# Reordered start-up work across engines, and a transposed down-projection for the 64-row routed blocks

A Trainium2 kernel in raw Bass, reviewed for correctness before it was run.

## The reference

~~~python
import numpy as np
import jax
import jax.numpy as jnp
def _softmax(x, axis=-1):
    return jax.nn.softmax(x, axis=axis)
def _gelu(x):
    return jax.nn.gelu(x, approximate=True)
def _silu(x):
    return jax.nn.silu(x)
def _sigmoid(x):
    return jax.nn.sigmoid(x)
def _layernorm(x, axis=-1, eps=1e-05):
    m = jnp.mean(x, axis=axis, keepdims=True)
    v = jnp.var(x, axis=axis, keepdims=True)
    return (x - m) / jnp.sqrt(v + eps)
def _scatter_add(tgt, idx, src, axis=0):
    return tgt.at[idx].add(src)
def _segment_sum(src, seg, n):
    return jax.ops.segment_sum(src, seg, n)
kernel_name = 'mk_prb_d1_jaxref_r4_463ead'
def setup_inputs(seed: int=0):
    np.random.seed(seed)
    _w = jnp.asarray
    def _L0_attn_setup():
        import jax, jax.numpy as jnp
        import numpy as np
        B, S, D, DV = (1, 1024, 256, 256)
        key = jax.random.key(seed)
        kq, kk, kv, ks, kp = jax.random.split(key, 5)
        return {'q': jax.random.normal(kq, (B, S, D), dtype=jnp.float32), 'k': jax.random.normal(kk, (B, S, D), dtype=jnp.float32), 'v': jax.random.normal(kv, (B, S, DV), dtype=jnp.float32), 'scale_factor': jax.random.normal(ks, (1,), dtype=jnp.float32), 'dropout_p': jax.random.uniform(kp, (1,), dtype=jnp.float32)}
    _L0_attn_in = _L0_attn_setup()
    def _L0_ffn_setup():
        import jax, jax.numpy as jnp
        import numpy as np
        import math
        N_EMBD = 256
        HIDDEN = 4 * N_EMBD
        N_EXPERTS = 8
        TOP_K = 2
        B, T = (4, 512)
        def new_gelu(x):
            c = math.sqrt(2.0 / math.pi)
            return 0.5 * x * (1.0 + jnp.tanh(c * (x + 0.044715 * x * x * x)))
        def _moe_forward(x, Wfc_s, bfc_s, Wproj_s, bproj_s, Wr, Wfc, bfc, Wproj, bproj):
            Bb, Tt, C = x.shape
            xf = x.reshape(Bb * Tt, C)
            N = Bb * Tt
            shared = new_gelu(xf @ Wfc_s + bfc_s) @ Wproj_s + bproj_s
            logits = xf @ Wr
            probs = jax.nn.softmax(logits, axis=-1)
            topk_p, topk_i = jax.lax.top_k(probs, TOP_K)
            topk_p = topk_p / jnp.sum(topk_p, axis=-1, keepdims=True)
            gate = jnp.zeros((N, N_EXPERTS), dtype=xf.dtype)
            gate = gate.at[jnp.arange(N)[:, None], topk_i].add(topk_p)
            routed = jnp.zeros_like(xf)
            for e in range(N_EXPERTS):
                h = new_gelu(xf @ Wfc[e] + bfc[e]) @ Wproj[e] + bproj[e]
                routed = routed + h * gate[:, e:e + 1]
            return (shared + routed).reshape(Bb, Tt, C)
        key = jax.random.key(seed)
        ks = jax.random.split(key, 10)
        s = 0.02
        return {'x': jax.random.normal(ks[0], (B, T, N_EMBD), dtype=jnp.float32), 'Wfc_s': jax.random.normal(ks[1], (N_EMBD, HIDDEN), dtype=jnp.float32) * s, 'bfc_s': jnp.zeros((HIDDEN,), dtype=jnp.float32), 'Wproj_s': jax.random.normal(ks[2], (HIDDEN, N_EMBD), dtype=jnp.float32) * s, 'bproj_s': jnp.zeros((N_EMBD,), dtype=jnp.float32), 'Wr': jax.random.normal(ks[3], (N_EMBD, N_EXPERTS), dtype=jnp.float32) * s, 'Wfc': jax.random.normal(ks[4], (N_EXPERTS, N_EMBD, HIDDEN), dtype=jnp.float32) * s, 'bfc': jnp.zeros((N_EXPERTS, HIDDEN), dtype=jnp.float32), 'Wproj': jax.random.normal(ks[5], (N_EXPERTS, HIDDEN, N_EMBD), dtype=jnp.float32) * s, 'bproj': jnp.zeros((N_EXPERTS, N_EMBD), dtype=jnp.float32)}
    _L0_ffn_in = _L0_ffn_setup()
    _d = {'L0_attn_q': _L0_attn_in['q'], 'L0_attn_k': _L0_attn_in['k'], 'L0_attn_v': _L0_attn_in['v'], 'L0_attn_scale_factor': _L0_attn_in['scale_factor'], 'L0_attn_dropout_p': _L0_attn_in['dropout_p'], 'L0_ffn_Wfc_s': _L0_ffn_in['Wfc_s'], 'L0_ffn_bfc_s': _L0_ffn_in['bfc_s'], 'L0_ffn_Wproj_s': _L0_ffn_in['Wproj_s'], 'L0_ffn_bproj_s': _L0_ffn_in['bproj_s'], 'L0_ffn_Wr': _L0_ffn_in['Wr'], 'L0_ffn_Wfc': _L0_ffn_in['Wfc'], 'L0_ffn_bfc': _L0_ffn_in['bfc'], 'L0_ffn_Wproj': _L0_ffn_in['Wproj'], 'L0_ffn_bproj': _L0_ffn_in['bproj']}
    _x0 = _d['L0_attn_q']
    _d['L0_attn_q'] = jax.random.normal(jax.random.fold_in(jax.random.key(seed), 1), (8, 512, 256), dtype=_x0.dtype)
    del _x0
    return _d
def reference(L0_attn_q, L0_attn_k, L0_attn_v, L0_attn_scale_factor, L0_attn_dropout_p, L0_ffn_Wfc_s, L0_ffn_bfc_s, L0_ffn_Wproj_s, L0_ffn_bproj_s, L0_ffn_Wr, L0_ffn_Wfc, L0_ffn_bfc, L0_ffn_Wproj, L0_ffn_bproj):
    def _L0_attn_ref(q, k, v, scale_factor, dropout_p):
        import jax, jax.numpy as jnp
        import numpy as np
        B, S, D, DV = (1, 1024, 256, 256)
        b, s, d = q.shape
        step = s // 4
        scale = q[:, ::step].reshape(b, -1)
        qk = jnp.einsum('bsd,btd->bst', q, k)
        scaled_qk = qk * scale[:, None, :]
        softmax_qk = jax.nn.softmax(scaled_qk, axis=-1)
        return jnp.einsum('bst,btv->bsv', softmax_qk, v)
    def _L0_ffn_ref(x, Wfc_s, bfc_s, Wproj_s, bproj_s, Wr, Wfc, bfc, Wproj, bproj):
        import jax, jax.numpy as jnp
        import numpy as np
        import math
        N_EMBD = 256
        HIDDEN = 4 * N_EMBD
        N_EXPERTS = 8
        TOP_K = 2
        B, T = (4, 512)
        def new_gelu(x):
            c = math.sqrt(2.0 / math.pi)
            return 0.5 * x * (1.0 + jnp.tanh(c * (x + 0.044715 * x * x * x)))
        def _moe_forward(x, Wfc_s, bfc_s, Wproj_s, bproj_s, Wr, Wfc, bfc, Wproj, bproj):
            Bb, Tt, C = x.shape
            xf = x.reshape(Bb * Tt, C)
            N = Bb * Tt
            shared = new_gelu(xf @ Wfc_s + bfc_s) @ Wproj_s + bproj_s
            logits = xf @ Wr
            probs = jax.nn.softmax(logits, axis=-1)
            topk_p, topk_i = jax.lax.top_k(probs, TOP_K)
            topk_p = topk_p / jnp.sum(topk_p, axis=-1, keepdims=True)
            gate = jnp.zeros((N, N_EXPERTS), dtype=xf.dtype)
            gate = gate.at[jnp.arange(N)[:, None], topk_i].add(topk_p)
            routed = jnp.zeros_like(xf)
            for e in range(N_EXPERTS):
                h = new_gelu(xf @ Wfc[e] + bfc[e]) @ Wproj[e] + bproj[e]
                routed = routed + h * gate[:, e:e + 1]
            return (shared + routed).reshape(Bb, Tt, C)
        return _moe_forward(x, Wfc_s, bfc_s, Wproj_s, bproj_s, Wr, Wfc, bfc, Wproj, bproj)
    x = L0_attn_q
    xn = _layernorm(x, axis=-1)
    x = x + _L0_attn_ref(xn, L0_attn_k, L0_attn_v, L0_attn_scale_factor, L0_attn_dropout_p) + _L0_ffn_ref(xn, L0_ffn_Wfc_s, L0_ffn_bfc_s, L0_ffn_Wproj_s, L0_ffn_bproj_s, L0_ffn_Wr, L0_ffn_Wfc, L0_ffn_bfc, L0_ffn_Wproj, L0_ffn_bproj)
    return x
_drawn_inputs = setup_inputs
def setup_inputs(seed=0):
    import zlib
    import numpy as np
    out = dict(_drawn_inputs(seed))
    spreads = {'L0_ffn_bfc_s': (0.0, 0.305),
     'L0_ffn_bproj_s': (0.0, 0.1),
     'L0_ffn_bfc': (0.0, 0.444),
     'L0_ffn_bproj': (0.0, 0.1)}
    factors = {}
    for name, (base, spread) in spreads.items():
        noise = np.random.default_rng([zlib.crc32(name.encode()), seed]).standard_normal(out[name].shape)
        drawn = base * np.exp(spread * noise) if base else spread * noise
        out[name] = jnp.asarray(drawn.astype(out[name].dtype))
    for name, factor in factors.items():
        out[name] = (out[name] * factor).astype(out[name].dtype)
    return out
~~~

## The kernel before

This version passed the check below.

Parts that the change does not touch are left out, as marked.

~~~python
from contextlib import ExitStack, contextmanager
import concourse.bass as bass
from concourse import mybir
TOKENS, D = 4096, 256
BATCH, QLEN, KEYS = 8, 512, 1024
HID, EXPERTS, TOP = 1024, 8, 2
P = 128
TILE = 256
SUB = TILE // P
DC = D // P
HC = HID // P
BANKS = 4
SHARED = TOKENS // TILE
UNIT = 64
UNIT_SHIFT = 6
UNITS = (TOKENS * TOP + EXPERTS * (UNIT - 1)) // UNIT
HALVES, QUARTERS = EXPERTS, EXPERTS - 1
FULLS = (UNITS - 2 * HALVES - QUARTERS) // 4
SMALL = HALVES + QUARTERS
ROUTED = FULLS + SMALL
Q0, MIXED = 2 * HALVES, 2 * SMALL
KINDS = ((0, 0, FULLS, TILE), (1, FULLS, FULLS + HALVES, P), (2, FULLS + HALVES, ROUTED, UNIT))
CAP = TOKENS + P
SPARE = EXPERTS * CAP
QT = TOKENS // P
KC = KEYS // P
KH = KC // 2
WS = 256.0
EPS = 1e-5
ROW = 2 * D
ROWX = ROW + 4
QUADS = 4
QW = ROW // QUADS
NA = 8
R0 = NA
S3 = NA + ROUTED
GATHERS = 4
WARM = 31
X_LOADS = ((0, 1), (1, 1), (2, 2), (4, 4), (8, 4), (12, 4))
# ... lines 40 to 43 left out
def moe_attention_block(nc, q, k, v, wfc_s, bfc_s, wproj_s, bproj_s, wr, wfc, bfc, wproj, bproj, out):
    f32, f16 = mybir.dt.float32, mybir.dt.float16
    i32, u32 = mybir.dt.int32, mybir.dt.uint32
    ALU = mybir.AluOpType
    ACT = mybir.ActivationFunctionType
    AX = mybir.AxisListType.X
# ... lines 50 to 58 left out
    def dram(name, shape, dt):
        return nc.dram_tensor(name, shape, dt, kind="Internal").ap()
# ... lines 61 to 68 left out
    with ctx:
        def sb(name, shape, dt):
            return ctx.enter_context(nc.sbuf_tensor(name, shape, dt))
        def sem(name):
            return ctx.enter_context(nc.semaphore(name))
# ... lines 74 to 152 left out
        v_split = sb("v_split", [P, 2, KC, D], f16)
        scale_b = sb2("scale_b", [P, KEYS], f32)
        prob = sb2("prob", [P, KEYS], f32)
        row_max = sb2("row_max", [P, 1], f32)
        neg_max = sb2("neg_max", [P, 1], f32)
        row_sum = sb2("row_sum", [P, 1], f32)
        inv_sum = sb2("inv_sum", [P, 1], f32)
        p_t = sb2("p_t", [P, 2, KC, P], f16)
        gap_exp = sb("gap_exp", [P, QT], f32)
        gates = sb("gates", [P, QT, TOP], f32)
        y_rows = sb("y_rows", [P, GATHERS, TOP, D], f32)
        y_sb = [t[:, 0:SUB * D].rearrange("p (a d) -> p a d", a=SUB) for t in prob]
        x_quad = [t[:, :, :].rearrange("p a n -> p (a n)")[:, 0:SUB * ROW].rearrange("p (t n) -> p t n", n=QW)
                  for t in x_split[0:2]]
        k_quad = [t[:, :].bitcast(f16).rearrange("p (t n) -> p t n", n=QW) for t in prob]
        w_fc = w_split
        w_pj = [t[:, :].bitcast(f16) for t in w_stage]
        k_split = [t[:, :, :, :].rearrange("p h c n -> p (h c n)").rearrange("p (c n) -> p c n", c=KH) for t in p_t]
        stages = [t[:, :] for t in w_stage] + [y_rows[:, :, :, :].rearrange("p g k d -> p (g k d)"),
                                               h32[:, :, :].rearrange("p c n -> p (c n)")]
        splits = [t[:, :] for t in w_split] + [t[:, :, :, :].rearrange("p h c n -> p (h c n)") for t in h_split]
        v_stage = y_rows[:, :, :, :].rearrange("p g k d -> p (g k) d")
        ps_h = ctx.enter_context(nc.psum_tensor("ps_h", [P, BANKS * 512], f32))
        ps_v = ctx.enter_context(nc.psum_tensor("ps_v", [P, 1024], f32))
        ps_t = ctx.enter_context(nc.psum_tensor("ps_t", [P, 1024], f32))
# ... lines 178 to 236 left out
        s_to = sem("s_to")
        s_row_tail = sem("s_row_tail")
        s_bias_e = sem("s_bias_e")
        s_wsc = sem("s_wsc")
        s_whi = sem("s_whi")
        s_wlo = sem("s_wlo")
        s_mm1 = sem("s_mm1")
        s_gelu = sem("s_gelu")
        s_hhi = sem("s_hhi")
        s_hlo = sem("s_hlo")
        s_mm2 = sem("s_mm2")
        s_ev = sem("s_ev")
        s_kv_hi = sem("s_kv_hi")
        s_kv_lo = sem("s_kv_lo")
        s_k_out = sem2("s_k_out")
        s_k_in = sem2("s_k_in")
        s_k_t = sem("s_k_t")
        s_gexp = sem("s_gexp")
        s_gate = sem("s_gate")
        s_tr2 = sem("s_tr2")
        s_xt2 = sem("s_xt2")
        s_qk = sem("s_qk")
        s_mul = sem("s_mul")
        s_nm = sem("s_nm")
        s_exp = sem("s_exp")
# ... lines 262 to 268 left out
        LNA, RA, RB, TABLE = 5, 9, 6, 50
        CONSTS = 19
        COUNT_READ, PAD_ROWS = 5, 6
        def chain(eng, s, start):
            at = [start]
            def settle():
                wait_ge(eng, s, at[0])
            def link(ins, wait=False):
                ins.then_inc(s, 1)
                at[0] = at[0] + 1
                if wait:
                    settle()
            return link, settle
# ... lines 282 to 284 left out
        @contextmanager
        def pairs(eng, first, end):
            with eng.Fori(0, (end - first) // 2) as m:
                yield eng.snap(m * 2 + first)
# ... lines 289 to 292 left out
        JOBS = 2 * EXPERTS
        SLOW = 10
# ... lines 295 to 300 left out
        LATE = list(range(NA * SUB, QT)) + list(range(NA * SUB))
        SUMS = (range(0, 5), range(5, 10), range(10, 15), range(15, 20), range(20, 24), range(24, 28), range(28, 32), ())
# ... lines 303 to 314 left out
        HH = HID // 2
# ... lines 316 to 319 left out
        def _(sp):
# ... lines 321 to 525 left out
            LAST = ROUTED - 1
# ... lines 527 to 569 left out
        def _(pool):
            g = nc.gpsimd
            g.memset(ident_h[:, :], 0.0).then_inc(s_iota, 1)
            g.memset(ident_f[:, :], 0.0).then_inc(s_iota, 1)
            g.memset(before[:, :], 1.0).then_inc(s_iota, 1)
            wait_ge(pool, s_iota, 3)
            for t in (ident_h, ident_f):
                g.affine_select(out=t[:, :], in_=t[:, :], compare_op=ALU.not_equal, fill=1.0, base=0,
# ... lines 578 to 598 left out
            g.memset(ends[:, :, :], 0.0).then_inc(s_const, 1)
            wait_ge(pool, s_const, CONSTS)
            def inv_std(i):
                par = i % 2
                wait_ge(pool, s_lna, (i + 1) * LNA)
                g.tensor_tensor(rstd[par][:, :], var_eps[par][:, :], neg_half[:, :], ALU.pow).then_inc(s_rstd, 1)
            def split_w_lo(m, piece):
                src, dst = stages[(m - 2) % 4], splits[(m - 2) % 4]
                if piece == 0:
                    wait_ge(pool, s_whi, m)
                at = piece * 1024
                g.tensor_tensor(dst[:, 2048 + at:3072 + at], src[:, at:at + 1024], dst[:, at:at + 1024],
                                ALU.subtract).then_inc(s_wlo, 1)
            def row_ends(i):
                wait_ge(pool, s_rb, (i + 1) * RB)
                for a in range(SUB):
                    end = x_split[i % 3][:, a, ROW:].bitcast(f32)
                    g.tensor_copy(end[:, 0:1], exp_all[:, (i * SUB + a) * TOP:(i * SUB + a) * TOP + 1]).then_inc(s_row_tail, 1)
                    g.tensor_copy(end[:, 1:2], token_2[:, i * SUB + a:i * SUB + a + 1]).then_inc(s_row_tail, 1)
                wait_ge(pool, s_row_tail, 2 * SUB * (i + 1))
            def send_rows(i, subs=range(SUB)):
                par = i % 2
                for a in subs:
                    for kk in range(TOP):
                        c = a * TOP + kk
                        g.indirect_dma_start(slots_x, bass.IndirectOffsetOnAxis(ap=pos_i[par][:, c:c + 1], axis=0),
                                             x_split[i % 3][:, a, :], None).then_inc(s_scat[par], 16)
            def scatter(i):
                row_ends(i)
                send_rows(i)
            inv_std(0)
            wait_ge(pool, s_bpj_in, 32)
            g.tensor_tensor(b_both[:, 0:D], b_both[:, 0:D], b_pj_s[:, :], ALU.add).then_inc(s_bias, 1)
            inv_std(1)
            row_ends(0)
            send_rows(0, (0,))
            inv_std(2)
            send_rows(0, (1,))
            for i in range(2, NA):
                inv_std(i + 1)
                scatter(i - 1)
            for u in range(QT):
                k, phase = u // 3, u % 3
                i = NA + 1 + k
                if phase == 0 and i < SHARED:
                    inv_std(i)
                if u == 0:
                    scatter(NA - 1)
                for n in range(JOBS):
                    for half in range(2):
                        if u == lo_slot(n, half):
                            wait_ge(pool, s_fin, u - 1)
                            split_w_lo(n + 2, half)
                if phase == 2 and i - 1 < SHARED:
                    scatter(i - 1)
            def scatter_y(j, par, n=TILE, mixed=False, first=False):
                wait_ge(pool, s_to, j + 1)
                wait_ge(pool, s_ev, 2 * (R0 + j) + 2)
                p = min(n, P)
                for a in range(n // p):
                    if not first or a:
                        wait_ge(pool, s_y_out, scattered(j, par, mixed) + 16 * a)
                    g.indirect_dma_start(tokens_y, bass.IndirectOffsetOnAxis(ap=to_i[par][0:p, a:a + 1], axis=0),
                                         y_sb[par][0:p, a, :], None).then_inc(s_y_out, 16)
            scatter_y(0, 0, mixed=True, first=True)
            scatter_y(1, 1, P, mixed=True)
# ... lines 665 to 675 left out
        def _(act):
            def scale_w(m):
                src = stages[(m - 2) % 4]
                act.wait_ge(s_w_in[(m - 2) % 4], 16 * ((m - 2) // 4 + 1))
                nc.scalar.mul(src, src, WS).then_inc(s_wsc, 1)
            def split_w_hi(m):
                n = m - 2
                src, dst = stages[n % 4], splits[n % 4]
                act.wait_ge(s_wsc, m - 1)
                if n in (2, 3):
                    act.wait_ge(s_mm2, 2 * NA)
                if n >= 4:
                    act.wait_ge(s_w_out[n % 4], 16 * (n // 4))
                nc.scalar.copy(dst[:, 0:2048], src).then_inc(s_whi, 1)
            def split_x_hi(i):
                par = i % 2
                if i >= 3:
                    act.wait_ge(s_scat[1 - par], 64 * ((i - 3) // 2 + 1))
                    act.wait_ge(s_tr, i - 2)
                act.wait_ge(s_xn, 2 * i + 2)
                nc.scalar.copy(x_half(i, 0), by_chunk(xn[par])).then_inc(s_hl, 1)
            def load_quads(j, par, n):
                act.wait_ge(s_xt2, j - 1)
                act.nop(nofuse=True)
                r = act.value_load(tab_x[0:1, ds(j, 1)], min_val=0, max_val=SPARE)
                for qd in range(QUADS // 2, QUADS):
                    src = slots_x[ds(r, n), qd * QW:(qd + 1) * QW].rearrange("(b t) f -> t b f", t=32)
                    act.dma_start(x_quad[par][qd * 32:(qd + 1) * 32, 0:n // 32, :], src).then_inc(s_xs_in[par], 16)
            def gelu(t, par, bias, first=False, n=TILE, banks=range(BANKS)):
                for b in banks:
                    act.wait_ge(s_mm1, BANKS * t + b + 1)
                    if not first:
                        act.wait_ge(s_hlo, BANKS * (t - 1) + b + 1)
                    for half in range(2):
                        hc = 2 * b + half
                        ins = nc.scalar.activation(h32[:, hc, 0:n], ps_h[:, hc * TILE:hc * TILE + n],
                                                   ACT.Gelu_apprx_tanh, bias=bias[:, hc:hc + 1], scale=1.0 / WS)
                    ins.then_inc(s_gelu, 1)
                    if b == 0 and not (isinstance(t, int) and t < 2):
                        act.wait_ge(s_mm2, 2 * (t - 1))
                    act.wait_ge(s_gelu, BANKS * t + b + 1)
                    nc.scalar.copy(h_split[par][:, 0, 2 * b:2 * b + 2, 0:n], h32[:, 2 * b:2 * b + 2, 0:n]).then_inc(s_hhi, 1)
            b_s = b_t[:, EXPERTS * HC:EXPERTS * HC + HC]
            act.wait_ge(s_const, CONSTS)
            nc.scalar.activation(gap_exp[:, 0:SUB], neg_half[:, :], ACT.Gelu_apprx_tanh).then_inc(s_warm, 1)
            for a in range(SUB):
                act.wait_ge(s_xn, a + 1)
                nc.scalar.copy(x_half(0, 0)[:, a], by_chunk(xn[0])[:, a]).then_inc(s_x0_hi, 1)
            for h in range(2):
                act.wait_ge(s_w0_in[h], 16)
                nc.scalar.mul(half_cols(w_shared[0], h), half_cols(w_stage[0], h), WS).then_inc(s_w0_hi[h], 1)
                if h == 0:
                    act.wait_ge(s_tr, 1)
                    nc.scalar.copy(x_t[:, 0, :, :], tr16[:, :].rearrange("p (c n) -> p c n", n=TILE)).then_inc(s_xt, 1)
            act.wait_ge(s_bt_tr, 1)
            nc.scalar.copy(b_t[:, :], bt_ps).then_inc(s_bt, 1)
            act.wait_ge(s_bt, 1)
            gelu(0, 0, b_s, first=True, banks=(0,))
            act.wait_ge(s_wproj_in, 16)
            nc.scalar.mul(w_shared[1][:, 0:1024], w_stage[1][:, 0:1024], WS).then_inc(s_w1_hi, 1)
            split_x_hi(1)
            gelu(0, 0, b_s, first=True, banks=(1,))
            act.wait_ge(s_tr, 2)
            nc.scalar.copy(x_t[:, 1, :, :], tr16[:, :].rearrange("p (c n) -> p c n", n=TILE)).then_inc(s_xt, 1)
            gelu(0, 0, b_s, first=True, banks=(2, 3))
            nc.scalar.mul(w_shared[1][:, 1024:2048], w_stage[1][:, 1024:2048], WS).then_inc(s_whi, 1)
            for i in range(1, NA):
                gelu(i, i % 2, b_s, banks=(0, 1))
                split_x_hi(i + 1)
                gelu(i, i % 2, b_s, banks=(2, 3))
                if i == 2:
                    act.wait_ge(s_kv_in[0], 32)
                    for h in range(2):
                        nc.scalar.copy(k_half(h, 0), k_rowwise(h)).then_inc(s_kv_hi, 1)
                if i == 4:
                    act.wait_ge(s_kv_in[1], 16)
                    nc.scalar.copy(v_split[:, 0, :, :], v_stage).then_inc(s_kv_hi, 1)
            def exp(u):
                par = u % 2
# ... lines 755 to 759 left out
            def p_hi(u):
                par = u % 2
                for kk in range(2):
# ... lines 763 to 765 left out
                    nc.scalar.copy(p_t[par][:, 0, 4 * kk:4 * kk + 4, :],
                                   ps_t[:, kk * 512:(kk + 1) * 512].rearrange("p (c n) -> p c n", n=P)).then_inc(s_phi, 1)
            def step2(j, par, n=TILE, following=None):
                if following is not None:
                    load_quads(j + 2, par, following)
# ... lines 771 to 774 left out
            for u in range(QT):
# ... lines 776 to 790 left out
                if u == 24:
                    act.wait_ge(s_ra, RA * SHARED)
                    act.wait_ge(s_warm, 1)
                    nc.scalar.activation(gap_exp[:, :], gap_all[:, :], ACT.Exp, scale=1.0 / WS).then_inc(s_gexp, 1)
            gelu(R0, 0, b_fc[0], banks=(2, 3))
            load_quads(2, 0, TILE)
# ... lines 797 to 816 left out
        def _(dve):
# ... lines 818 to 873 left out
            def split_x_lo(i):
                par = i % 2
                wait_ge(dve, s_hl, 2 * i - 1)
                ve.tensor_tensor(x_half(i, 1), by_chunk(xn[par]), x_half(i, 0), ALU.subtract).then_inc(s_hl, 1)
            def slots_first(r, bank=misc):
                rpar = r % 2
                rb, _ = chain(dve, s_rb, r * RB)
# ... lines 881 to 884 left out
                rb(ve.tensor_tensor(slot_of[:, :, :], rk_ps(bank).rearrange("p (a e) -> p a e", a=SUB),
                                    region[:, :].unsqueeze(1).to_broadcast([P, SUB, EXPERTS]), ALU.add))
            def slots_rest(r):
                rpar = r % 2
                rb, rb_settle = chain(dve, s_rb, r * RB + 2)
# ... lines 890 to 897 left out
                rb(ve.tensor_copy(pos_i[rpar][:, :], pos_r))
            def front_b(norm=None, split=None, route=None, bank=misc):
                if norm is not None:
                    normalize(norm)
# ... lines 902 to 905 left out
                if route is not None:
                    slots_rest(route)
            def split_h(t, par, n=TILE, banks=range(BANKS)):
                for b in banks:
                    dve.wait_ge(s_hhi, BANKS * t + b + 1)
                    ve.tensor_tensor(h_split[par][:, 1, 2 * b:2 * b + 2, 0:n], h32[:, 2 * b:2 * b + 2, 0:n],
                                     h_split[par][:, 0, 2 * b:2 * b + 2, 0:n], ALU.subtract).then_inc(s_hlo, 1)
            def evict_shared(i, t, part=None):
                for a in range(SUB) if part is None else (part,):
                    u = i * SUB + a
                    dve.wait_ge(s_mm2, 2 * t + a + 1)
                    ve.scalar_tensor_tensor(out=acc[:, u, :], in0=ps_y[a][:, :], scalar=1.0 / WS,
                                            in1=acc[:, u, :], op0=ALU.mult, op1=ALU.add).then_inc(s_ev, 1)
            front_a(stat=0)
            normalize(0)
# ... lines 921 to 924 left out
            def split_w0_lo(h):
                dve.wait_ge(s_w0_hi[h], 1)
                ve.scalar_tensor_tensor(out=half_cols(w_shared[0], h, 2048), in0=half_cols(w_stage[0], h), scalar=WS,
                                        in1=half_cols(w_shared[0], h), op0=ALU.mult, op1=ALU.subtract
                                        ).then_inc(s_w0_lo[h], 1)
            def split_w1_lo(piece):
                dve.wait_ge(s_whi if piece else s_w1_hi, 1)
                at = piece * 1024
                ve.scalar_tensor_tensor(out=w_shared[1][:, 2048 + at:3072 + at], in0=w_stage[1][:, at:at + 1024], scalar=WS,
                                        in1=w_shared[1][:, at:at + 1024], op0=ALU.mult, op1=ALU.subtract
                                        ).then_inc(s_wlo, 1)
            split_w0_lo(0)
            front_a(stat=1)
            split_w0_lo(1)
            dve.wait_ge(s_wr_in, 16)
            link, _ = chain(dve, s_wr, 0)
            link(ve.tensor_scalar(wr32[:, :, :], wr32[:, :, :], WS, None, ALU.mult), wait=True)
            link(ve.tensor_copy(wr_s[:, :, 0:EXPERTS], wr32[:, :, :]), wait=True)
            link(ve.tensor_tensor(wr_s[:, :, EXPERTS:], wr32[:, :, :], wr_s[:, :, 0:EXPERTS], ALU.subtract))
            ve.memset(mask_sum[:, :], 0.0).then_inc(s_msum0, 1)
            normalize(1)
            split_w1_lo(0)
            dve.wait_ge(s_const, CONSTS)
            dve.wait_ge(s_msum0, 1)
            split_x_lo(1)
            front_a(route=0)
            front_b(route=0)
            split_h(0, 0)
            def split_key_lo(h):
                dve.wait_ge(s_kv_hi, 1 + h)
                ve.tensor_tensor(k_half(h, 1), k_rowwise(h), k_half(h, 0), ALU.subtract).then_inc(s_kv_lo, 1)
            def split_value_lo():
                dve.wait_ge(s_kv_hi, 3)
                ve.tensor_tensor(v_split[:, 1, :, :], v_stage, v_split[:, 0, :, :], ALU.subtract).then_inc(s_kv_lo, 1)
            def turn_keys(m):
                h, at = m // 2, 8 * (m % 2)
                dve.wait_ge(s_k_in[h], 16 * QUADS)
                ve.transpose(k_t[:, :, m * TILE:(m + 1) * TILE].rearrange("p c (b t) -> p b c t", t=32),
                             k_quad[h][:, at:at + 8, :].rearrange("p b (r c) -> p b c r", r=32)).then_inc(s_k_t, 1)
            for i in range(1, NA):
                front_a(stat=i + 1, route=i)
                split_h(i, i % 2, banks=(0,))
                front_b(norm=i + 1)
                split_h(i, i % 2, banks=(1,))
                front_b(split=i + 1)
                if i == 1:
                    split_w1_lo(1)
                split_h(i, i % 2, banks=(2,))
                slots_first(i)
                copy_xt(i + 1)
                split_h(i, i % 2, banks=(3,))
                evict_shared(i - 1, i - 1, part=0)
                slots_rest(i)
                evict_shared(i - 1, i - 1, part=1)
                if i in (2, 3):
                    split_key_lo(i - 2)
                if i in (4, 5):
                    turn_keys(i - 4)
                if i in (5, 6):
                    turn_keys(i - 3)
            def scale_scores(u):
# ... lines 986 to 995 left out
                dve.wait_ge(s_mul, u + 1)
                ve.tensor_scalar(neg_max[par][:, :], row_max[par][:, :], -1.0, None, ALU.mult).then_inc(s_nm, 1)
            def p_lo(u):
                par = u % 2
# ... lines 1000 to 1003 left out
                for kk in range(2):
                    dve.wait_ge(s_phi, 2 * u + kk + 1)
                    ve.tensor_tensor(p_t[par][:, 1, 4 * kk:4 * kk + 4, :],
                                     ps_t[:, kk * 512:(kk + 1) * 512].rearrange("p (c n) -> p c n", n=P),
                                     p_t[par][:, 0, 4 * kk:4 * kk + 4, :], ALU.subtract).then_inc(s_plo, 1)
            def finish(u):
                par = u % 2
                dve.wait_ge(s_inv, u + 1)
                dve.wait_ge(s_pv, u + 1)
                ve.scalar_tensor_tensor(out=acc[:, u, :], in0=ps_y[par][:, :], scalar=inv_sum[par][:, 0:1],
                                        in1=acc[:, u, :], op0=ALU.mult, op1=ALU.add).then_inc(s_fin, 1)
            split_value_lo()
            scale_scores(0)
# ... lines 1017 to 1028 left out
            def tables(u):
# ... lines 1030 to 1085 left out
                if u == 26:
# ... lines 1087 to 1090 left out
                    settle()
                    link(ve.tensor_reduce(step_r[:, :], past_up[:, :, :], AX, ALU.add), wait=True)
                    link(ve.tensor_tensor(step_r[:, :], step_r[:, :], step_b[:, :], ALU.add), wait=True)
                    in_order(tab_x, step_r, SPARE)
                if u == 28:
                    dve.wait_ge(s_gexp, 1)
                    glink(ve.tensor_scalar(gates[:, :, 0], gap_exp[:, :], 1.0, None, ALU.add), wait=True)
                    glink(ve.reciprocal(gates[:, :, 0], gates[:, :, 0]), wait=True)
                    glink(ve.tensor_tensor(gates[:, :, 1], gap_exp[:, :], gates[:, :, 0], ALU.mult))
            def turn_slots(j, par, n=TILE):
                dve.wait_ge(s_xs_in[par], nth(j, par, 16 * QUADS))
                if not (isinstance(j, int) and j < 2):
                    dve.wait_ge(s_mm1, BANKS * (R0 + j - 1))
                ve.transpose(x_t[:, par, :, 0:n].rearrange("p c (b t) -> p b c t", t=32),
                             x_quad[par][:, 0:n // 32, :].rearrange("p b (r c) -> p b c r", r=32)).then_inc(s_xt2, 1)
# ... lines 1106 to 1134 left out
            split_h(R0, 0, banks=(2, 3))
            def evict(t, par, bias, subs=SUB, first=False):
                for a in range(subs):
                    dve.wait_ge(s_mm2, 2 * t + a + 3 - subs)
                    ve.scalar_tensor_tensor(out=y_sb[par][:, a, :], in0=ps_y[a][:, :], scalar=1.0 / WS,
                                            in1=bias[:, 0:D], op0=ALU.mult, op1=ALU.add).then_inc(s_ev, SUB // subs)
            def rows_of(j, par, n=TILE, mixed=False):
                p = min(n, P)
                dve.wait_ge(s_bpjx_in[par], nth(j, par))
                dve.wait_ge(s_tail[par], nth(j, par))
                if not (isinstance(j, int) and j < 2):
                    dve.wait_ge(s_y_out, scattered(j - 1, 1 - par, mixed))
                ve.scalar_tensor_tensor(out=to_i[par][0:p, 0:n // p], in0=tail[par][0:p, 0:n // p, 0],
                                        scalar=b_pj[par][0:p, D:D + 1], in1=tail[par][0:p, 0:n // p, 1],
                                        op0=ALU.not_equal, op1=ALU.add).then_inc(s_to, 1)
            def evict2(j, par, n=TILE):
                evict(R0 + j, par, b_pj[par], SUB if n == TILE else 1, first=isinstance(j, int) and j < 2)
            def body2(j, par, prev=TILE, this=TILE, following=TILE, mixed=True):
                split_h(R0 + j, par, this, banks=(0, 1, 2))
                turn_slots(j + 1, 1 - par, n=following)
                split_h(R0 + j, par, this, banks=(3,))
                rows_of(j - 1, 1 - par, prev, mixed)
                evict2(j - 1, 1 - par, prev)
            body2(1, 1, this=P)
            body2(2, 0, prev=P, following=P)
            with pairs(dve, 3, Q0 - 1) as j:
                body2(j, 1, this=P)
                body2(j + 1, 0, prev=P, following=P)
            body2(Q0 - 1, 1, this=P)
            body2(Q0, 0, prev=P, following=UNIT)
            with pairs(dve, Q0 + 1, MIXED - 1) as j:
                body2(j, 1, this=UNIT)
                body2(j + 1, 0, prev=UNIT, following=UNIT)
# ... lines 1168 to 1179 left out
            def add_routed(p):
# ... lines 1181 to 1184 left out
                for kk in range(TOP):
                    if kk:
                        dve.wait_ge(s_gated, 2 * p + 1)
                    ve.scalar_tensor_tensor(out=acc[:, u, :], in0=y_rows[:, n, kk, :], scalar=gates[:, u, kk:kk + 1],
                                            in1=acc[:, u, :], op0=ALU.mult, op1=ALU.add).then_inc(s_gated, 1)
            for i in range(NA, SHARED):
                t = S3 + i - NA
# ... lines 1192 to 1194 left out
                else:
                    if i > NA + 1:
                        dve.wait_ge(s_gated, TOP * SUMS[i - NA - 1][0])
                    evict_shared(i - 1, t - 1)
                    dve.wait_ge(s_ev, 2 * t)
                    for p in SUMS[i - NA - 1]:
                        add_routed(p)
# ... lines 1202 to 1204 left out
        def _(pe):
            mm = nc.tensor.matmul
            TERMS = ((0, 0), (0, 1), (1, 0))
# ... lines 1208 to 1253 left out
            def up_banks(t, x, w, banks, cols=TILE):
                wv = w[:, :].rearrange("p (h c n) -> p h c n", h=2, c=DC)
                for b in banks:
# ... lines 1257 to 1260 left out
                    for hc in (2 * b, 2 * b + 1):
                        n = 0
                        for wl, xl in TERMS:
                            for c in range(DC):
                                ins = mm(ps_h[:, hc * TILE:hc * TILE + cols], wv[:, wl, c, hc * P:(hc + 1) * P],
                                         x[:, xl * DC + c, 0:cols], start=n == 0, stop=n == 3 * DC - 1)
                                n += 1
                    ins.then_inc(s_mm1, 1)
            def up_shared(i, t, banks=range(BANKS)):
                pe.wait_ge(s_xt, i + 1)
                up_banks(t, x_t[:, i, :, :], w_shared[0], banks)
            def down(t, par, w, subs=range(SUB), each=1):
                pe.wait_ge(s_hlo, BANKS * (t + 1))
                wv = w[:, :].rearrange("p (h c n) -> p h c n", h=2, c=HC)
                for a in subs:
                    if isinstance(t, int) and t == R0:
                        pe.wait_ge(s_fin, QT - 1 + a)
                    elif not (isinstance(t, int) and t == 0):
                        pe.wait_ge(s_ev, 2 * (t - 1) + a + 1)
                    n = 0
                    for wl, xl in TERMS:
                        for c in range(HC):
                            ins = mm(ps_y[a][:, :], h_split[par][:, xl, c, a * P:(a + 1) * P], wv[:, wl, c, :],
                                     start=n == 0, stop=n == 3 * HC - 1)
                            n += 1
                    ins.then_inc(s_mm2, each)
            pe.wait_ge(s_const, CONSTS)
            for n in range(WARM):
                mm(ps_v[:, 0:P], ident_h[:, :], ident_h[:, :], start=True, stop=True)
            for a in range(SUB):
                pe.wait_ge(s_x0_lo, a + 1)
                ins = transpose_quads(x_split[0], subs=(a,))
            ins.then_inc(s_tr, 1)
            pe.wait_ge(s_bias_in, 32)
            nb = EXPERTS * HC + HC
            nc.tensor.transpose(bt_ps, b_rows[:, :], ident_f[0:nb, 0:nb]).then_inc(s_bt_tr, 1)
            def keep_busy(count):
                for n in range(count):
                    mm(ps_v[:, 0:P], ident_h[:, :], ident_h[:, :], start=True, stop=True)
            def up_first():
# ... lines 1301 to 1303 left out
                for hc in range(2):
                    n = 0
                    for wl, xl in TERMS:
                        if wl and hc == 0:
                            pe.wait_ge(s_w0_lo[0], 1)
                        for c in range(DC):
                            ins = mm(ps_h[:, hc * TILE:(hc + 1) * TILE], wv[:, wl, c, hc * P:(hc + 1) * P],
                                     x_t[:, 0, xl * DC + c, :], start=n == 0, stop=n == 3 * DC - 1)
                            n += 1
                ins.then_inc(s_mm1, 1)
            up_first()
            up_shared(0, 0, (1,))
            pe.wait_ge(s_w0_lo[1], 1)
            up_shared(0, 0, (2,))
            pe.wait_ge(s_wr, 3)
            pe.wait_ge(s_bt, 1)
            router(0)
            up_shared(0, 0, (3,))
            tr1(1)
            keep_busy(18)
            rank(0)
            up_shared(1, 1, (0,))
            router(1)
            def down_first(a, terms):
                wv = w_shared[1][:, :].rearrange("p (h c n) -> p h c n", h=2, c=HC)
                pe.wait_ge(s_hlo, BANKS)
                for n in terms:
                    wl, xl = TERMS[n]
                    for c in range(HC):
                        ins = mm(ps_y[a][:, :], h_split[0][:, xl, c, a * P:(a + 1) * P], wv[:, wl, c, :],
                                 start=n == 0 and c == 0, stop=n == 2 and c == HC - 1)
                return ins
            up_shared(1, 1, (1, 2, 3))
            pe.wait_ge(s_whi, 1)
            down_first(0, (0, 1))
            rank(1)
# ... lines 1340 to 1342 left out
            for a in range(SUB):
                down_first(a, (2,)).then_inc(s_mm2, 1)
            router(2)
            for i in range(2, NA):
# ... lines 1347 to 1353 left out
            def scores(u):
# ... lines 1355 to 1358 left out
                else:
                    pe.wait_ge(s_k_t, KC // 2)
                    pe.wait_ge(s_gelu, BANKS * (NA - 1) + 2 * par + 2)
                for half in range(2):
                    n = 0
                    for kl, ql in TERMS:
                        for c in range(DC):
# ... lines 1366 to 1368 left out
                            n += 1
                ins.then_inc(s_qk, 1)
            def transpose_probs(u):
                pe.wait_ge(s_exp, u + 1)
# ... lines 1373 to 1375 left out
                for kk in range(2):
                    if u:
                        pe.wait_ge(s_plo, 2 * (u - 1) + kk + 1)
                    for c in range(4 * kk, 4 * kk + 4):
                        ins = nc.tensor.transpose(ps_t[:, c * P:(c + 1) * P], prob[u % 2][:, c * P:(c + 1) * P], ident_f[:, :])
                    ins.then_inc(s_pt, 1)
            def side_read(u):
                k, phase = u // 3, u % 3
# ... lines 1384 to 1392 left out
            def side_work(u):
# ... lines 1394 to 1396 left out
                if phase < 2 and i - 1 < SHARED:
                    if u < 2:
                        pe.wait_ge(s_ev, 2 * NA)
                    else:
                        pe.wait_ge(s_fin, u - 1)
# ... lines 1402 to 1409 left out
            def values(u):
                par = u % 2
                if u < 2:
                    pe.wait_ge(s_kv_lo, 3)
                    pe.wait_ge(s_ev, 2 * NA)
                else:
                    pe.wait_ge(s_fin, u - 1)
                side_read(u)
                n = 0
                for kk in range(2):
                    pe.wait_ge(s_plo, 2 * u + kk + 1)
                    for vl, pl in TERMS:
                        for c in range(4 * kk, 4 * kk + 4):
                            ins = mm(ps_y[par][:, :], p_t[par][:, pl, c, :], v_split[:, vl, c, :],
                                     start=n == 0, stop=n == 3 * KC - 1)
                            n += 1
                ins.then_inc(s_pv, 1)
            def up2(j, par, n=TILE, banks=range(BANKS)):
                pe.wait_ge(s_xt2, j + 1)
                pe.wait_ge(s_wfc_in[par], nth(j, par))
                up_banks(R0 + j, x_t[:, par, :, :], w_fc[par], banks, cols=n)
            def down2(j, par, n=TILE):
                pe.wait_ge(s_wpj_in[par], nth(j, par))
                if n == TILE:
                    down(R0 + j, par, w_pj[par])
                else:
                    down(R0 + j, par, w_pj[par], subs=(0,), each=SUB)
            scores(0)
            down(NA - 1, (NA - 1) % 2, w_shared[1], (0,))
            scores(1)
            down(NA - 1, (NA - 1) % 2, w_shared[1], (1,))
            for u in range(QT):
                transpose_probs(u)
                if u + 2 < QT:
                    scores(u + 2)
                else:
                    up2(0, 0, banks=(0, 1) if u == QT - 2 else (2, 3))
                side_work(u)
                if u:
                    values(u - 1)
            def body2(j, par, prev=TILE, this=TILE):
                up2(j, par, this)
                down2(j - 1, 1 - par, prev)
            values(QT - 1)
            with pairs(pe, 1, Q0 + 1) as j:
                body2(j, 1, this=P)
                body2(j + 1, 0, prev=P)
            with pairs(pe, Q0 + 1, MIXED + 1) as j:
                body2(j, 1, this=UNIT)
                body2(j + 1, 0, prev=UNIT)
            with pairs(pe, MIXED + 1, ROUTED) as j:
                body2(j, 1)
                body2(j + 1, 0)
            for i in range(NA, SHARED):
                t = S3 + i - NA
                up_shared(i, t)
                if i == NA:
                    down2(ROUTED - 1, 0)
                else:
                    down(t - 1, (t - 1) % 2, w_shared[1])
            down(S3 + SHARED - 1 - NA, (S3 + SHARED - 1 - NA) % 2, w_shared[1])
_INS = ["L0_attn_q", "L0_attn_k", "L0_attn_v", "L0_ffn_Wfc_s", "L0_ffn_bfc_s", "L0_ffn_Wproj_s", "L0_ffn_bproj_s",
        "L0_ffn_Wr", "L0_ffn_Wfc", "L0_ffn_bfc", "L0_ffn_Wproj", "L0_ffn_bproj"]
_OUTS = [((8, 512, 256), "float32")]
def kernel(**inputs):
# ... lines 1475 to 1480 left out
    for name in _INS:
        a = _np.ascontiguousarray(inputs[name])
        arrays[f"in_{name}_dram"] = a
        args.append(nc.dram_tensor(f"in_{name}_dram", a.shape, _mybir.dt.from_np(a.dtype), kind="ExternalInput").ap())
    for n, (shape, dtype) in enumerate(_OUTS):
        dt = _mybir.dt.from_np(_np.dtype(dtype))
        args.append(nc.dram_tensor(f"out_{n}_dram", shape, dt, kind="ExternalOutput").ap())
# ... lines 1488 to 1491 left out
~~~

## The change

The change shortens the start-up phase. The router-weight split moves from the vector engine to ScalarE and GpSimd, and the first two shared tiles are re-interleaved so that the tensor engine gets its operands sooner. For the seven 64-row routed blocks, the second matmul now uses the projection weights as the stationary operand and streams only 64 token columns. The transposed result is scaled into spare columns of `prob[1]`, turned back by two PE transposes one block later, and given its bias on the way to `y_sb`.

~~~diff
--- before.py
+++ after.py
@@ -161,8 +161,9 @@
         gap_exp = sb("gap_exp", [P, QT], f32)
         gates = sb("gates", [P, QT, TOP], f32)
         y_rows = sb("y_rows", [P, GATHERS, TOP, D], f32)
         y_sb = [t[:, 0:SUB * D].rearrange("p (a d) -> p a d", a=SUB) for t in prob]
+        y_turned = prob[1][:, SUB * D:SUB * D + DC * UNIT]
         x_quad = [t[:, :, :].rearrange("p a n -> p (a n)")[:, 0:SUB * ROW].rearrange("p (t n) -> p t n", n=QW)
                   for t in x_split[0:2]]
         k_quad = [t[:, :].bitcast(f16).rearrange("p (t n) -> p t n", n=QW) for t in prob]
         w_fc = w_split
@@ -245,8 +246,9 @@
         s_hhi = sem("s_hhi")
         s_hlo = sem("s_hlo")
         s_mm2 = sem("s_mm2")
         s_ev = sem("s_ev")
+        s_back = sem("s_back")
         s_kv_hi = sem("s_kv_hi")
         s_kv_lo = sem("s_kv_lo")
         s_k_out = sem2("s_k_out")
         s_k_in = sem2("s_k_in")
@@ -626,15 +628,16 @@
             def scatter(i):
                 row_ends(i)
                 send_rows(i)
             inv_std(0)
+            inv_std(1)
+            wait_ge(pool, s_wr, 2)
+            g.tensor_tensor(wr_s[:, :, EXPERTS:], wr32[:, :, :], wr_s[:, :, 0:EXPERTS], ALU.subtract).then_inc(s_wr, 1)
             wait_ge(pool, s_bpj_in, 32)
             g.tensor_tensor(b_both[:, 0:D], b_both[:, 0:D], b_pj_s[:, :], ALU.add).then_inc(s_bias, 1)
-            inv_std(1)
             row_ends(0)
-            send_rows(0, (0,))
             inv_std(2)
-            send_rows(0, (1,))
+            send_rows(0)
             for i in range(2, NA):
                 inv_std(i + 1)
                 scatter(i - 1)
             for u in range(QT):
@@ -728,18 +731,21 @@
                     act.wait_ge(s_tr, 1)
                     nc.scalar.copy(x_t[:, 0, :, :], tr16[:, :].rearrange("p (c n) -> p c n", n=TILE)).then_inc(s_xt, 1)
             act.wait_ge(s_bt_tr, 1)
             nc.scalar.copy(b_t[:, :], bt_ps).then_inc(s_bt, 1)
+            act.wait_ge(s_wr_in, 16)
+            nc.scalar.mul(wr32[:, :, :], wr32[:, :, :], WS).then_inc(s_wr, 1)
+            act.wait_ge(s_wr, 1)
+            nc.scalar.copy(wr_s[:, :, 0:EXPERTS], wr32[:, :, :]).then_inc(s_wr, 1)
             act.wait_ge(s_bt, 1)
             gelu(0, 0, b_s, first=True, banks=(0,))
+            split_x_hi(1)
             act.wait_ge(s_wproj_in, 16)
             nc.scalar.mul(w_shared[1][:, 0:1024], w_stage[1][:, 0:1024], WS).then_inc(s_w1_hi, 1)
-            split_x_hi(1)
-            gelu(0, 0, b_s, first=True, banks=(1,))
+            nc.scalar.mul(w_shared[1][:, 1024:2048], w_stage[1][:, 1024:2048], WS).then_inc(s_whi, 1)
             act.wait_ge(s_tr, 2)
             nc.scalar.copy(x_t[:, 1, :, :], tr16[:, :].rearrange("p (c n) -> p c n", n=TILE)).then_inc(s_xt, 1)
-            gelu(0, 0, b_s, first=True, banks=(2, 3))
-            nc.scalar.mul(w_shared[1][:, 1024:2048], w_stage[1][:, 1024:2048], WS).then_inc(s_whi, 1)
+            gelu(0, 0, b_s, first=True, banks=(1, 2, 3))
             for i in range(1, NA):
                 gelu(i, i % 2, b_s, banks=(0, 1))
                 split_x_hi(i + 1)
                 gelu(i, i % 2, b_s, banks=(2, 3))
@@ -935,22 +941,20 @@
                                         ).then_inc(s_wlo, 1)
             split_w0_lo(0)
             front_a(stat=1)
             split_w0_lo(1)
-            dve.wait_ge(s_wr_in, 16)
-            link, _ = chain(dve, s_wr, 0)
-            link(ve.tensor_scalar(wr32[:, :, :], wr32[:, :, :], WS, None, ALU.mult), wait=True)
-            link(ve.tensor_copy(wr_s[:, :, 0:EXPERTS], wr32[:, :, :]), wait=True)
-            link(ve.tensor_tensor(wr_s[:, :, EXPERTS:], wr32[:, :, :], wr_s[:, :, 0:EXPERTS], ALU.subtract))
             ve.memset(mask_sum[:, :], 0.0).then_inc(s_msum0, 1)
             normalize(1)
-            split_w1_lo(0)
             dve.wait_ge(s_const, CONSTS)
             dve.wait_ge(s_msum0, 1)
+            split_h(0, 0, banks=(0,))
             split_x_lo(1)
             front_a(route=0)
+            split_w1_lo(0)
             front_b(route=0)
-            split_h(0, 0)
+            split_h(0, 0, banks=(1,))
+            front_a(stat=2)
+            split_h(0, 0, banks=(2, 3))
             def split_key_lo(h):
                 dve.wait_ge(s_kv_hi, 1 + h)
                 ve.tensor_tensor(k_half(h, 1), k_rowwise(h), k_half(h, 0), ALU.subtract).then_inc(s_kv_lo, 1)
             def split_value_lo():
@@ -960,16 +964,26 @@
                 h, at = m // 2, 8 * (m % 2)
                 dve.wait_ge(s_k_in[h], 16 * QUADS)
                 ve.transpose(k_t[:, :, m * TILE:(m + 1) * TILE].rearrange("p c (b t) -> p b c t", t=32),
                              k_quad[h][:, at:at + 8, :].rearrange("p b (r c) -> p b c r", r=32)).then_inc(s_k_t, 1)
-            for i in range(1, NA):
+            front_a(route=1)
+            normalize(2)
+            split_h(1, 1, banks=(0,))
+            split_x_lo(2)
+            split_w1_lo(1)
+            slots_first(1)
+            copy_xt(2)
+            split_h(1, 1, banks=(1, 2))
+            evict_shared(0, 0, part=0)
+            split_h(1, 1, banks=(3,))
+            slots_rest(1)
+            evict_shared(0, 0, part=1)
+            for i in range(2, NA):
                 front_a(stat=i + 1, route=i)
                 split_h(i, i % 2, banks=(0,))
                 front_b(norm=i + 1)
                 split_h(i, i % 2, banks=(1,))
                 front_b(split=i + 1)
-                if i == 1:
-                    split_w1_lo(1)
                 split_h(i, i % 2, banks=(2,))
                 slots_first(i)
                 copy_xt(i + 1)
                 split_h(i, i % 2, banks=(3,))
@@ -1146,13 +1160,25 @@
                     dve.wait_ge(s_y_out, scattered(j - 1, 1 - par, mixed))
                 ve.scalar_tensor_tensor(out=to_i[par][0:p, 0:n // p], in0=tail[par][0:p, 0:n // p, 0],
                                         scalar=b_pj[par][0:p, D:D + 1], in1=tail[par][0:p, 0:n // p, 1],
                                         op0=ALU.not_equal, op1=ALU.add).then_inc(s_to, 1)
+            def evict_turned(j):
+                dve.wait_ge(s_mm2, 2 * (R0 + j) + 2)
+                ve.tensor_scalar(y_turned, ps_y[0][:, 0:DC * UNIT], 1.0 / WS, None, ALU.mult).then_inc(s_ev, 1)
             def evict2(j, par, n=TILE):
-                evict(R0 + j, par, b_pj[par], SUB if n == TILE else 1, first=isinstance(j, int) and j < 2)
+                if n == UNIT:
+                    dve.wait_ge(s_back, j - Q0 + 1)
+                    ve.tensor_tensor(y_sb[par][0:UNIT, 0, :], ps_y[1][0:UNIT, :], b_pj[par][0:UNIT, 0:D], ALU.add
+                                     ).then_inc(s_ev, 1)
+                else:
+                    evict(R0 + j, par, b_pj[par], SUB if n == TILE else 1, first=isinstance(j, int) and j < 2)
             def body2(j, par, prev=TILE, this=TILE, following=TILE, mixed=True):
-                split_h(R0 + j, par, this, banks=(0, 1, 2))
+                first = 2 if following == UNIT else 3
+                split_h(R0 + j, par, this, banks=range(first))
                 turn_slots(j + 1, 1 - par, n=following)
+                split_h(R0 + j, par, this, banks=range(first, 3))
+                if prev == UNIT:
+                    evict_turned(j - 1)
                 split_h(R0 + j, par, this, banks=(3,))
                 rows_of(j - 1, 1 - par, prev, mixed)
                 evict2(j - 1, 1 - par, prev)
             body2(1, 1, this=P)
@@ -1319,10 +1345,11 @@
             pe.wait_ge(s_bt, 1)
             router(0)
             up_shared(0, 0, (3,))
             tr1(1)
-            keep_busy(18)
+            keep_busy(9)
             rank(0)
+            keep_busy(6)
             up_shared(1, 1, (0,))
             router(1)
             def down_first(a, terms):
                 wv = w_shared[1][:, :].rearrange("p (h c n) -> p h c n", h=2, c=HC)
@@ -1427,11 +1454,31 @@
             def up2(j, par, n=TILE, banks=range(BANKS)):
                 pe.wait_ge(s_xt2, j + 1)
                 pe.wait_ge(s_wfc_in[par], nth(j, par))
                 up_banks(R0 + j, x_t[:, par, :, :], w_fc[par], banks, cols=n)
+            def down_turned(j, par):
+                pe.wait_ge(s_hlo, BANKS * (R0 + j + 1))
+                pe.wait_ge(s_ev, 2 * (R0 + j - 1) + 1)
+                wv = w_pj[par].rearrange("p (h c n) -> p h c n", h=2, c=HC)
+                for f in range(DC):
+                    n = 0
+                    for wl, xl in TERMS:
+                        for c in range(HC):
+                            ins = mm(ps_y[0][:, f * UNIT:(f + 1) * UNIT], wv[:, wl, c, f * P:(f + 1) * P],
+                                     h_split[par][:, xl, c, 0:UNIT], start=n == 0, stop=n == 3 * HC - 1)
+                            n += 1
+                ins.then_inc(s_mm2, SUB)
+            def turn_back(j):
+                wait_ge(pe, s_ev, 2 * (R0 + j) + 1)
+                for f in range(DC):
+                    ins = nc.tensor.transpose(ps_y[1][0:UNIT, f * P:(f + 1) * P], y_turned[:, f * UNIT:(f + 1) * UNIT],
+                                              ident_f[:, :])
+                ins.then_inc(s_back, 2)
             def down2(j, par, n=TILE):
                 pe.wait_ge(s_wpj_in[par], nth(j, par))
-                if n == TILE:
+                if n == UNIT:
+                    down_turned(j, par)
+                elif n == TILE:
                     down(R0 + j, par, w_pj[par])
                 else:
                     down(R0 + j, par, w_pj[par], subs=(0,), each=SUB)
             scores(0)
@@ -1446,21 +1493,27 @@
                     up2(0, 0, banks=(0, 1) if u == QT - 2 else (2, 3))
                 side_work(u)
                 if u:
                     values(u - 1)
-            def body2(j, par, prev=TILE, this=TILE):
+            def body2(j, par, prev=TILE, this=TILE, back=False):
                 up2(j, par, this)
+                if back:
+                    turn_back(j - 2)
                 down2(j - 1, 1 - par, prev)
             values(QT - 1)
             with pairs(pe, 1, Q0 + 1) as j:
                 body2(j, 1, this=P)
                 body2(j + 1, 0, prev=P)
-            with pairs(pe, Q0 + 1, MIXED + 1) as j:
-                body2(j, 1, this=UNIT)
+            body2(Q0 + 1, 1, this=UNIT)
+            body2(Q0 + 2, 0, prev=UNIT)
+            with pairs(pe, Q0 + 3, MIXED + 1) as j:
+                body2(j, 1, this=UNIT, back=True)
                 body2(j + 1, 0, prev=UNIT)
-            with pairs(pe, MIXED + 1, ROUTED) as j:
-                body2(j, 1)
-                body2(j + 1, 0)
+            body2(MIXED + 1, 1, back=True)
+            with pairs(pe, MIXED + 2, ROUTED - 1) as j:
+                body2(j, 0)
+                body2(j + 1, 1)
+            body2(ROUTED - 1, 0)
             for i in range(NA, SHARED):
                 t = S3 + i - NA
                 up_shared(i, t)
                 if i == NA:
~~~

## The check

The check is the build for the chip, then a run in the instruction-level simulator with its race detector on. The run must end, and the outputs must be finite and agree with the reference within bounds. The ways it can end:

A. it passes
B. a data race: two accesses to the same memory (SBUF, PSUM or DRAM) that nothing orders, a PSUM bank conflict among them
C. a semaphore race: a wait that different increments can meet, or an increment or clear that is not ordered with a wait and can change what the wait sees
D. deadlock or hang: instructions wait on each other for ever, whether the build finds the cycle, the simulator stops, or the run times out
E. NaN or inf turns up in an output or on the way
F. wrong values: finite, but they differ from the reference by more than the check allows
G. a read of memory that was never written or still holds another tile's data, or an access out of bounds
H. the build refuses the kernel: no space, an operand or instruction that the hardware rules do not allow, or a check of the builder such as low-precision accumulation
I. the chip stops the program with an error

## The review, before the run

**Turned blocks, coverage.** `Q0` = 16, `MIXED` = 30 and `ROUTED` = 43, so the 64-row blocks are j = 17, 19, …, 29, all of parity 1. PE now runs 1–16, 17, 18, six pairs over 19–30, 31, five pairs over 32–41, then 42. Every j appears once with the right parity. `turn_back` runs for 17…27 in the loop and for 29 in `body2(MIXED + 1, 1, back=True)`.

**Counts.** `s_back` gains 2 per turn. The wait `j - Q0 + 1` asks for 2, 4, …, 14, which matches. `s_ev` still gains 2 per block: one in `evict_turned`, one in `evict2`. `s_mm2` gains `SUB` once per block, as before.

**`ps_y[0]`.** `down_turned` waits for `2 * (R0 + j - 1) + 1`, the first eviction of the full block ahead. The next full block's a=0 waits for the odd count that `evict_turned` supplies.

**`ps_y[1]`.** `turn_back(j)` waits for `2 * (R0 + j) + 1`, which lies after both evictions of block j-1. The following `down` for a=1 waits for the even count, after `evict2` has read the bank. Existing `evict`/`down` overlap implies that the two `ps_y` tensors sit in different banks.

**`y_turned`.** It occupies `prob[1]` columns 512–639, while `y_sb[1]` ends at 512, so in-flight scatters do not touch it. DVE rewrites it only after an earlier `s_back` wait.

**Deadlock.** This is the least trusted place. `evict2(17)` now needs `turn_back(17)`, which follows `up2(19)` on PE.
- `up2(19)` needs `turn_slots(19)`, which is earlier in the same DVE body.
- It needs `gelu(18)`, which needs `split_h(17)` and the down of block 16.
- It needs the `w_fc` and x loads of block 19. The SP listing is hidden. A cycle arises only if SP waits for block 17's eviction, to reload `b_pj[1]`, before it issues block 19's x or `w_fc` loads. That order would have stalled the old kernel too, so it is unlikely.
- `rows_of(17)` precedes the new wait, so its counts still advance.

**Layout and numerics.** The stationary slice is [128 hid, 128 out] and the moving slice is [128 hid, 64 tokens], giving [128, 64] per f. The transpose has K=128, M=64, N=128 and gives [64, 128]. Scaling by 1/WS happens once, and the bias is added afterwards. Only the 64 freshly written columns of `h_split` are read. The PSUM page of the Trainium skill says a group's start clears written bits over the whole bank and leaves data intact; group f=0 is complete by then, as in `up_banks`.

**Start-up: `s_wr`.** ACT makes 1, waits for it, and makes 2. Pool waits for 2 and makes 3. PE waits for 3. This is one strict chain.

**Start-up: cycles.**
- DVE's first `split_h` needs `gelu(0)` bank 0, which needs `up_first`; that needs `split_w0_lo(0)`, already issued.
- ACT waits for `s_tr` 2 before gelu banks 1–3. `tr1(1)` needs `s_hl` 2, made from the earlier `split_x_hi(1)` and `split_x_lo(1)`, and PE reaches it without those gelus.
- Pool's `inv_std(2)` follows `row_ends(0)`. DVE finishes `slots_rest(0)` and `front_a(stat=2)` before `normalize(2)` needs the result.
- `slots_first(1)` needs `rank(1)`, which sits behind `down_first` waiting for `s_hlo` 4. All of block 0's splits come earlier on DVE.
- `split_x_lo(2)` needs ACT past gelu(1) banks 0 and 1, which need block 0's `s_hlo`.

**`keep_busy(6)` after `rank(0)`.** It writes `ps_v[:, 0:P]` while DVE may read rank results from `misc`. The old 18 matmuls already ran while DVE could read router logits from `misc`, so `misc` should be clear of that bank. `ps_y[0]` is first used later, on the same engine.

**Weights and bank order.** `s_w1_hi` and `s_whi` still guard both `split_w1_lo` pieces, `s_wlo` still reaches 2, and bank order for `s_hhi` and `s_hlo` is kept. The old `link` is not paired with a `settle`, so the table code must define its own.

Chances: A 0.81, B 0.05, C 0.02, D 0.06, E 0.01, F 0.02, G 0.01, H 0.02, I 0.00.

Forecast: A.

## The result

The version passed the check. It also gave the right result on a Trainium2 chip.

## Which parts matter

Each of these was run through the same check:

- the change without its part at lines 630 to 741 (from `wait_ge(pool, s_bpj_in, 32)`) of the kernel before: deadlocked ("DeadlockException: Deadlock detected! / simulate(): machine quiescent with 14 timeline(s) still parked — deadlock: /   core 0 I-2322: parked on SemWait { wait: SyncWait { sync_type: semaphore, id: 169, ant_name: Some("s_rb"), wait_mode: sem_ge_imm, wait_value: Some(6), wait_reg: None }, receive_overhead_ns: 8 }")

## Why

**What the left-out run decides.** `s_wr` needs three increments before PE passes `pe.wait_ge(s_wr, 3)`. The change deletes DVE's three `link(...)` lines. In their place ACT scales `wr32` and copies it into `wr_s`, one increment each, and Pool subtracts for the third.

The run without the part at lines 630 to 741 keeps the deletion and loses the replacements. It deadlocked with a wait parked on `s_rb` at 6. The likely chain, in code order:
- PE's `pe.wait_ge(s_wr, 3)` stands before `router(0)` and `rank(0)`, so neither runs.
- DVE's `front_a(route=0)` and `front_b(route=0)` need them. `slots_rest(0)` therefore never brings `s_rb` to 6.
- Pool's `row_ends(0)` opens with `wait_ge(pool, s_rb, (i + 1) * RB)`, which is 6 for i = 0. It waits for DVE, and DVE waits for PE.

The message names neither the engine nor `s_wr`. Another wait for 6 in code not printed could be the parked one.

**The `s_wr` chain in the full change.** ACT adds 1, waits for 1, and adds the second. Pool runs `wait_ge(pool, s_wr, 2)`, then adds the third. Each value has one producer, and each read of `wr32` or `wr_s` follows its write. If Pool waited for 1, its subtraction could race ACT's copy (not run).

**New order of block 0.** ACT now waits for `s_tr` 2 before `gelu` banks 1 to 3. `tr1(1)` stands after PE's bank 3 and needs block 1's split. The split's ACT half, `split_x_hi(1)`, stands before that wait. Of block 0's `split_h` work, only `split_h(0, 0, banks=(0,))` stands before its DVE half, `split_x_lo(1)`. Had the change put the whole `split_h(0, 0)` before `split_x_lo(1)`, ACT, DVE and PE would have closed a cycle (not run).

**The 64-row blocks.** They are j = 17, 19, …, 29. Take 17:
- `down_turned(17)` waits for `2 * (R0 + j - 1) + 1`, block 16's first eviction, before it writes `ps_y[0]`.
- `evict_turned` adds the odd `s_ev` count. That count releases `turn_back` and, later, a = 0 of block 18's `down`. It also means both of block 16's evictions are past, so `ps_y[1]` is free.
- `ins.then_inc(s_back, 2)` meets `dve.wait_ge(s_back, j - Q0 + 1)` at 2, 4, …, 14. An increment of 1 would leave the first wait at 1 of 2 (not run).
- `evict2` adds the even count, which guards a = 1 of block 18's `down`.

**The wait that reaches into the next block.** `evict2(17)` stands in DVE's body 18 and waits for `turn_back(17)`, which stands in PE's body 19 after `up2(19)`. DVE issues `turn_slots(19)` earlier in body 18, so for its turned rows `up2(19)` does not wait for the held DVE instruction. Had `turn_slots` followed `evict2`, each would have waited for the other (not run).

**Scratch and numbers.** `y_turned` is columns 512 to 639 of `prob[1]`, past `y_sb[1]`. DVE rewrites it for block 19 only after the `s_back` wait of block 17. The factor 1/WS is applied once, in `evict_turned`, and the bias is added after the turn. Column group f = 1 starts in the bank of f = 0. By the Trainium skill's PSUM page, a start clears the written bits and leaves the data, and f = 0 is complete by then.

**Not settled.** No run left out the transposed down-projection, the `keep_busy` split or the PE loop regrouping alone. For these the evidence is the full version's pass and the printed code. The SP loads and the placement of `ps_y` and `misc` are not printed.

## On a chip

This version also gave the right result on a Trainium2 chip, so for the run made the chip agrees with the simulator's check. One right result does not show that every interleaving is safe: the Trainium skill's TensorE page says the clock warm-up point varies from run to run, so engine timing shifts, and the semaphore chains in the code must hold whatever the timing.

## The review in hindsight

The forecast was right. Two steps carried it: "ACT makes 1, waits for it, and makes 2. Pool waits for 2 and makes 3. PE waits for 3", and the walk through the start-up cycles. The left-out run fits the first, since without the ACT and Pool part the program deadlocks.

One step is unsound if "stalled" is read as hung. Of an SP that waits for block 17's eviction before issuing block 19's loads, the review says: "That order would have stalled the old kernel too". The old `evict2(17)` waited only for `s_mm2`, which `down2(17)` in PE's body 18 supplies, before `up2(19)`. For the `w_fc` loads, such an SP order could have cost the old kernel time, but by these waits it closed no cycle. The old version's pass therefore could not exclude that order for `w_fc`; the new version's pass does. The dependence of `evict2(17)` on PE's body 19 is new, and comparing the two `evict2` bodies shows it.

## What to carry to other kernels

When work moves from one engine to another, count every producer of the semaphore on both sides of the move: here the run with the deletion but not the replacements deadlocked. The parked wait that the tool prints may be several engines away from the missing increment, so follow it back in code order. When an eviction is made to wait for another engine's next block, check, on every engine, that nothing the awaited instruction needs depends on what stands behind the new wait; a pass of the earlier version says nothing about a dependence it did not have.
